# A change to a kernel

A Trainium2 kernel in raw Bass. Each change is traced through the code before it is run; then its result is given, and at the end why.

## The inputs

From the reference program:

~~~python
kernel_name = 'mk_audio_tower_d1_tok_audfeat256_r4_8f0d27'
~~~

The reference program's inputs, by name, type and shape:

~~~text
x: float32 [64, 1, 10240]
L0_tok_conv0_w: float32 [128, 1, 10]
L0_tok_conv0_b: float32 [128]
L0_tok_conv1_w: float32 [128, 128, 8]
L0_tok_conv1_b: float32 [128]
L0_tok_conv2_w: float32 [128, 128, 4]
L0_tok_conv2_b: float32 [128]
L0_tok_conv3_w: float32 [128, 128, 4]
L0_tok_conv3_b: float32 [128]
L0_tok_n0_w: float32 [128]
L0_tok_n0_b: float32 [128]
L0_tok_n1_w: float32 [128]
L0_tok_n1_b: float32 [128]
L0_tok_n2_w: float32 [128]
L0_tok_n2_b: float32 [128]
L0_tok_n3_w: float32 [128]
L0_tok_n3_b: float32 [128]
L0_tok_n4_w: float32 [128]
L0_tok_n4_b: float32 [128]
L0_tok_mlp_w1: float32 [128, 512]
L0_tok_mlp_b1: float32 [512]
L0_tok_mlp_w2: float32 [512, 512]
L0_tok_mlp_b2: float32 [512]
L0_tok_mlp_w3: float32 [512, 1]
L0_tok_mlp_b3: float32 [1]
L0_attn_Q: float32 [8, 32, 64]
L0_attn_K: float32 [8, 32, 64]
L0_attn_VO: float32 [8, 64, 64]
L0_ffn_hl_w: float32 [4, 16, 64]
L0_ffn_hl_b: float32 [4, 16]
L0_ffn_wq: float32 [4, 4, 16, 16]
L0_ffn_wk: float32 [4, 16, 16]
L0_ffn_wv: float32 [4, 16, 16]
L0_ffn_gate_w: float32 [4, 4, 64]
L0_ffn_gate_b: float32 [4, 4]
L0_ffn_ln_g: float32 [16]
L0_ffn_ln_b: float32 [16]
L0_ffn_fc1_w: float32 [16, 16]
L0_ffn_fc1_b: float32 [16]
L0_ffn_fc2_w: float32 [16, 16]
L0_ffn_fc2_b: float32 [16]
L0_ffn_fnorm_g: float32 [16]
L0_ffn_fnorm_b: float32 [16]
L0_ffn_fgate_w: float32 [4, 64]
~~~

## The kernel

This version passes the check below. Parts that the changes do not touch are left out, as marked.

~~~python
from contextlib import ExitStack
import numpy as np
import concourse.bass as bass
from concourse import mybir
F32 = mybir.dt.float32
BF16 = mybir.dt.bfloat16
F32R = mybir.dt.float32r
ALU = mybir.AluOpType
ACT = mybir.ActivationFunctionType
AX = mybir.AxisListType
P = 128
B = 64
# ... lines 13 to 31 left out
def ge(eng, sem, value):
    if not isinstance(value, int) or value > 0:
        eng.wait_ge(sem, value)
def mark(eng, sem):
    eng.sem_inc(sem, 1)
# ... lines 37 to 62 left out
        for entries, at in ((MLP_KEPT, 0), (MLP_RAW, size(MLP_KEPT)), (LATER, size(MLP_KEPT))):
# ... lines 64 to 83 left out
def conv_phase(nc, sem, d, wts, feat, spare):
    with ExitStack() as ph:
# ... lines 86 to 150 left out
        s_poolmark, s_pemark, s_spmark = sem("s_poolmark"), sem("s_pemark"), sem("s_spmark")
# ... lines 152 to 225 left out
        def _(sp):
# ... lines 227 to 236 left out
            with sp.Fori(0, NGRP // 2 - 1) as pair:
                for u in range(2):
                    sp.wait_ge(s_split, pair * 2 + (u + 1))
                    mark(sp, s_spmark)
# ... lines 241 to 243 left out
        def _(pool):
            def edges0(m, buf):
                pool.wait_ge(s_a0free, (m + 1) * NQ)
                mark(pool, s_poolmark)
# ... lines 248 to 254 left out
            def edges(i, t, kind, part):
                pool.wait_ge(s_lo, n12_of(i, t))
                mark(pool, s_poolmark)
# ... lines 258 to 265 left out
            def split(g, u):
# ... lines 267 to 269 left out
                mark(pool, s_poolmark)
                pool.tensor_copy(xs[u][:, HI, :], xw[u][:, :]).then_inc(s_xhi, 1)
                pool.wait_ge(s_xhi, g + 1)
                mark(pool, s_poolmark)
# ... lines 274 to 291 left out
        def _(pe):
# ... lines 293 to 311 left out
            def stat_t(g, sets):
# ... lines 313 to 315 left out
                mark(pe, s_pemark)
# ... lines 317 to 332 left out
            def turn(n, b):
# ... lines 334 to 336 left out
                mark(pe, s_pemark)
# ... lines 338 to 479 left out
        def _(dve):
            done = {}
            def prep(ins, sem=s_prep):
                ins.then_inc(sem, 1)
# ... lines 484 to 488 left out
            prep(dve.tensor_reduce(wmean[:, 0:1], w0[:, :], AX.X, ALU.add))
            prep(dve.tensor_scalar(wmean[:, 0:1], wmean[:, 0:1], 1.0 / C, None, ALU.mult))
# ... lines 491 to 494 left out
            dve.tensor_tensor(gram[:, :], pa[:, 1, 0:P], wmask[:, :], ALU.mult)
            dve.tensor_scalar(selv[:, :], rowsel[:, :], 1.0 / (C - 1), None, ALU.mult)
            dve.tensor_tensor(bc[:, :], cols[:, 0:3], pa[:, 2, 0:3], ALU.subtract)
            prep(dve.tensor_tensor(w0[:, :], w0[:, :], n0w[:, :], ALU.mult))
            def products(g, u):
# ... lines 500 to 502 left out
                dve.tensor_tensor(prod[:, :].rearrange("p (a n) -> p a n", a=2), pa[:, 0:2, :],
                                  xw[u][:, :].rearrange("p (a n) -> p a n", a=2), ALU.mult).then_inc(s_zused, 1)
# ... lines 505 to 509 left out
            def normalise_x(g, u):
                dve.wait_ge(s_tr, g + 1)
                x = xw[u][:, :].rearrange("p (a n) -> p a n", a=G)
                dve.tensor_tensor(x, pa[:, :, 0:CH0], x, ALU.mult).then_inc(s_xn, 1)
# ... lines 514 to 521 left out
            def normalise(i, t, kind, part, n, b):
# ... lines 523 to 527 left out
                dve.scalar_tensor_tensor(yn[b][:, :], y[b][:, :], cols[:, g:g + 1], pr[:, :], ALU.mult,
                                         ALU.mult).then_inc(s_yn, 1)
            def finish(i, t, kind, part, n, b):
                dve.wait_ge(s_yn, n)
                bias = cols[:, COL[kind][1]:COL[kind][1] + 1]
                if kind == "c3":
                    dst = feat[:, (i - 1) * G * T:i * G * T] if isinstance(i, int) else feat[:, bass.ds((i - 1) * (G * T), G * T)]
                    dve.tensor_scalar(dst, yn[b][:, :], bias, 0.0, ALU.add, ALU.max)
                    return
                ge(dve, s_lo, n12_of(i, t) - 1)
                dve.tensor_scalar(act3[:, :], yn[b][:, :], bias, 0.0, ALU.add, ALU.max).then_inc(s_act, 1)
# ... lines 539 to 569 left out
            prep(dve.tensor_tensor(w0[:, :], w0[:, :], n0bw[:, :], ALU.add), s_w0prep)
            prep(dve.tensor_tensor(w0f[:, :, :], w0[:, :].unsqueeze(1).broadcast_to((P, 2, C)),
                                   parity[:, :].unsqueeze(2).broadcast_to((P, 2, C)), ALU.mult), s_w0prep)
# ... lines 573 to 580 left out
            prep(dve.tensor_reduce(m, w[:, :, :], AX.X, ALU.add), s_wprep)
            prep(dve.tensor_scalar(m, m, 1.0 / C, None, ALU.mult), s_wprep)
# ... lines 583 to 601 left out
def mlp_phase(nc, sem, d, wts, feat, imp):
# ... lines 603 to 608 left out
    with ExitStack() as ph:
# ... lines 610 to 686 left out
        def _(dve):
# ... lines 688 to 694 left out
            def body(it, r, has):
# ... lines 696 to 702 left out
                for m in range(KT):
                    if has(2):
                        dve.wait_ge(s_g2, (c - 2) * KT + (m + 1))
                        if m == 0:
                            ge(dve, s_m3, c - 3)
                            dve.tensor_scalar(acc[r % 2][:, :], z2[r % 2][:, m, :], w3[:, m:m + 1], None, ALU.mult).then_inc(s_acc, 1)
                        else:
                            dve.wait_ge(s_acc, (c - 2) * KT + m)
                            dve.scalar_tensor_tensor(acc[r % 2][:, :], z2[r % 2][:, m, :], w3[:, m:m + 1], acc[r % 2][:, :],
                                                     ALU.mult, ALU.add).then_inc(s_acc, 1)
# ... lines 713 to 721 left out
def pool_phase(nc, sem, wts, feat, imp, tok):
    NB = BANK // TN
    NT = B // NB
    with ExitStack() as ph:
        def tmp(name, shape, dt=F32):
            return ph.enter_context(nc.sbuf_tensor("po_" + name, shape, dt))
        ident, upto, before, centre, iota, gb = (wts[n] for n in ("ident", "upto", "before", "centre", "iota", "n4"))
# ... lines 729 to 743 left out
        py = ph.enter_context(nc.psum_tensor("po_py", [P, 2, BANK], F32))
# ... lines 745 to 837 left out
        def _(dve):
# ... lines 839 to 841 left out
            dve.tensor_scalar(imp[:, :], imp[:, :], 1e-5, None, ALU.add).then_inc(s_imp, 1)
# ... lines 843 to 845 left out
            dve.scalar_tensor_tensor(imp[:, :], imp[:, :], float(TN), rsum[:, :], ALU.mult, ALU.mult).then_inc(s_imp, 1)
# ... lines 847 to 850 left out
            def body(it, r, has):
# ... lines 852 to 856 left out
                if has(4):
# ... lines 858 to 860 left out
                    dve.tensor_tensor(yn[r][:, :], cen[r][:, :], pr[:, :], ALU.mult).then_inc(s_norm, 1)
                if has(3):
# ... lines 863 to 866 left out
                    dve.tensor_tensor(diag[:, :, :], ident.unsqueeze(1).broadcast_to((P, XB, P)),
                                      rc[:, :].unsqueeze(2).broadcast_to((P, XB, P)), ALU.mult).then_inc(s_diag, 1)
# ... lines 869 to 877 left out
def layernorm(dve, act, s_v, s_a, count, x, out, work, stat, groups, width, eps):
# ... lines 879 to 881 left out
    def vector():
        dve.tensor_reduce(stat[:, 0, 0:groups], xv, AX.X, ALU.add).then_inc(s_v, 1)
        dve.wait_ge(s_v, count + 1)
        dve.tensor_scalar(stat[:, 0, 0:groups], stat[:, 0, 0:groups], 1.0 / width, None, ALU.mult).then_inc(s_v, 1)
# ... lines 886 to 888 left out
        dve.tensor_reduce(stat[:, 1, 0:groups], wv, AX.X, ALU.add).then_inc(s_v, 1)
# ... lines 890 to 892 left out
        return dve.tensor_tensor(ov, ov, bc(stat[:, 1, 0:groups]), ALU.mult)
# ... lines 894 to 899 left out
D = TN
H1, R1 = 8, 32
NH, NE, DH = 4, 4, 16
def norm_phase(nc, sem, name, tok, xn):
    with ExitStack() as ph:
        work = ph.enter_context(nc.sbuf_tensor(name + "_work", [P, B, D], F32))
# ... lines 906 to 919 left out
def attn_phase(nc, sem, wts, xn, tok):
# ... lines 921 to 927 left out
    with ExitStack() as ph:
# ... lines 929 to 952 left out
        s_pemark, s_poolmark = sem("at_pemark"), sem("at_poolmark")
        s_s, s_max, s_x, s_mT, s_sT, s_exp = (sem("at_" + n) for n in ("s", "max", "x", "mT", "sT", "exp"))
        s_pv, s_cev, s_sum, s_sev, s_rs = (sem("at_" + n) for n in ("pv", "cev", "sum", "sev", "rs"))
        s_y, s_w, s_half, s_add = (sem("at_" + n) for n in ("y", "w", "half", "add"))
# ... lines 957 to 970 left out
        def _(pool):
            pool.tensor_copy(xs[:, :, :], group_of(0)).then_inc(s_xs, 1)
            pool.tensor_copy(xv[0][:, :, :], group_of(0)).then_inc(s_xv, 1)
            def body(it, r, has):
                j, g, gp = it * 8 + r, it * 2 + r // GB, r // GB
                if has(0) and r % GB == 0 and piece_at(it, r, 1) is not None:
                    pool.wait_ge(s_q, g * QP + 1)
                    mark(pool, s_poolmark)
                    pool.tensor_copy(xs[:, :, :], group_of(g + 1)).then_inc(s_xs, 1)
                if has(0) and r % GB == 2 and piece_at(it, r, 1) is not None:
                    ge(pool, s_pv, g * GB)
                    mark(pool, s_poolmark)
                    pool.tensor_copy(xv[1 - gp][:, :, :], group_of(g + 1)).then_inc(s_xv, 1)
                if has(2):
# ... lines 985 to 987 left out
                    mark(pool, s_poolmark)
                    pool.tensor_tensor(h[:, 0:4, :], h[:, 0:4, :], h[:, 4:8, :], ALU.add).then_inc(s_half, 1)
                    pool.wait_ge(s_half, 3 * j - 5)
                    mark(pool, s_poolmark)
                    pool.tensor_tensor(h[:, 0:2, :], h[:, 0:2, :], h[:, 2:4, :], ALU.add).then_inc(s_half, 1)
                    pool.wait_ge(s_half, 3 * j - 4)
                    mark(pool, s_poolmark)
                    pool.tensor_tensor(h[:, 0, :], h[:, 0, :], h[:, 1, :], ALU.add).then_inc(s_half, 1)
                    pool.wait_ge(s_half, 3 * j - 3)
                    mark(pool, s_poolmark)
                    pool.tensor_tensor(t, t, h[:, 0, :], ALU.add).then_inc(s_add, 1)
            steps(pool, B, LAG, 8, body)
        @block.tensor
        def _(pe):
            wts.wait(pe)
            pe.wait_ge(s_prep, 3)
            def piece(g, k):
                if k == 0:
                    pe.wait_ge(s_xs, g + 1)
                    ge(pe, s_qev, g * QP)
                    mark(pe, s_pemark)
# ... lines 1009 to 1098 left out
                if has(0):
                    act.wait_ge(s_x, j + 1)
                    ge(act, s_rs, j - 1)
                    act.activation(mT[:, :], pX[:, 0, :], ACT.Copy, scale=-1.0).then_inc(s_mT, 1)
                if has(0) and piece_at(it, r, 1) is not None:
                    take(g + 1, piece_at(it, r, 1), 1 - gp)
            steps(act, B, LAG, 8, body)
        @block.vector
        def _(dve):
            wts.wait(dve)
            dve.tensor_copy(pick[:, :, :], msel[:, :, :]).then_inc(s_prep, 1)
            dve.memset(mx[:, :], 0.0).then_inc(s_prep, 1)
            dve.memset(ones[:, :, :], 0.0).then_inc(s_prep, 1)
            dve.wait_ge(s_prep, 3)
            for hg in range(HG):
                dve.memset(ones[:, hg, hg:hg + 1], 1.0).then_inc(s_prep, 1)
            def body(it, r, has):
                j = it * 8 + r
                if has(0):
                    dve.wait_ge(s_s, j + 1)
                    dve.tensor_reduce(mx[:, :].rearrange("p (i c) -> p i c", c=R1)[:, :, 0:HG],
                                      pS[:, :, 0:HG * P].rearrange("p i (h u) -> p i h u", h=HG), AX.X, ALU.max).then_inc(s_max, 1)
                if has(2):
                    dve.wait_ge(s_x, j + 1)
                    dve.reciprocal(rs[:, :].rearrange("p (i h) -> p i h", h=HG),
                                   pX[:, 2, :].rearrange("p (i c) -> p i c", c=R1)[:, :, 0:HG]).then_inc(s_rs, 1)
                    dve.wait_ge(s_rs, j - 1)
                    dve.wait_ge(s_y, j - 1)
                    ge(dve, s_add, j - 3)
                    dve.tensor_tensor(yw[r % 2][:, :, :].rearrange("p (c k) e -> p c k e", c=2),
                                      pY[:, :, 0:4 * D].rearrange("p c (k e) -> p c k e", e=D),
                                      rs[:, :].rearrange("p (c k) -> p c k", c=2).unsqueeze(3).broadcast_to((P, 2, 4, D)), ALU.mult).then_inc(s_w, 1)
            steps(dve, B, LAG, 8, body)
def mix_phase(nc, sem, wts, xn, tok, dram):
    GB = BANK // P
    NG = B // GB
    QP = 8
    KX, KSX, KQ, KK, KV = 0, 1, 2, 6, 7
    HP = 32
    WG = D + NH + NH * NE
    LAG = 22
    PREP = 10
    SCALE = float(np.sqrt(DH))
    LINKS, FL = 13, 3
    TP = 4
    GATE = NE * WG
    X1, X2, X3, X4 = 1, 2, 3, 4
    XL, ZL = 6, 5
    with ExitStack() as ph:
        def tmp(name, shape, dt=F32):
            return ph.enter_context(nc.sbuf_tensor("mx_" + name, shape, dt))
        def bank(name, shape):
            return ph.enter_context(nc.psum_tensor("mx_" + name, shape, F32))
        ident, masks, hlw, hlbc, hlb = (wts[n] for n in ("ident", "masks", "hlw", "hlb_col", "hlb"))
        wqk, wv, selg, gateb = (wts[n] for n in ("ffq", "ffv", "selg", "gateb"))
        lng, lnb, fng, fnb = (wts[n] for n in ("lng", "lnb", "fng", "fnb"))
        fc1, fc1b, fc2, fc2b, fgate = (wts[n] for n in ("fc1", "fc1b", "fc2", "fc2b", "fgate"))
        low, high, minus, top_row = (wts["rowc"][:, i:i + 1] for i in range(4))
        wh, wl = (tmp(n, [P, NE + 1, P], F32R) for n in ("wh", "wl"))
        sh, sB = (tmp(n, [P, BANK], F32R) for n in ("sh", "sB"))
        eye = tmp("eye", [P, P], BF16)
        causal, causalT = (tmp(n, [P, NH, NE, P], BF16) for n in ("causal", "causalT"))
        xs = tmp("xs", [P, GB, D])
        TWO = 2 * P
        NP = GB // 2
        xT, sxT = tmp("xT", [P, TWO]), tmp("sxT", [P, BANK])
        qT = [tmp(f"qT{i}", [P, NE, BANK]) for i in range(2)]
        kT = [tmp(f"kT{i}", [P, BANK]) for i in range(2)]
        v1 = [tmp(f"v1_{i}", [P, GB, P]) for i in range(2)]
        mskT = [tmp(f"mskT{i}", [P, BANK]) for i in range(2)]
        mx = tmp("mx", [P, NE, P])
        qA = [tmp(f"qA{i}", [P, NE, P]) for i in range(2)]
        exT = [tmp("exT_first", [P, 2, 2, BANK]), tmp("exT_last", [P, 2, BANK])]
        om = tmp("om", [P, NE, P])
        raw = [tmp(f"raw{i}", [P, GB * NE, WG]) for i in range(2)]
        GR = GB * NH
        rs, gl = tmp("rs", [P, GB * NE, NH]), tmp("gl", [P, GB * NE, NH * NE])
        lg, wg = tmp("lg", [P, GB, NH * NE]), tmp("wg", [P, GB * NE, NH])
        top, tot = tmp("top", [P, GR]), tmp("tot", [P, GR])
        prod, half = tmp("prod", [P, GB, NE, D]), tmp("half", [P, GB, 2, D])
        fg, sqs = tmp("fg", [P, GB, D]), tmp("sqs", [P, GB, D])
        mean, istd = tmp("mean", [P, GR]), tmp("istd", [P, GR])
        resid, mhalf = tmp("resid", [P, D]), tmp("mhalf", [P, 1])
        f = [tmp(f"f{i}", [P, GB, D]) for i in range(2)]
        fT, hr, hT, hxT = (tmp(n, [P, TWO]) for n in ("fT", "hr", "hT", "hxT"))
        ones = tmp("ones", [HP, P])
        hid = [tmp(f"hid{i}", [P, GB, D]) for i in range(2)]
        hsq = tmp("hsq", [P, GB, D])
        hx = [tmp(f"hx{i}", [P, GB, D]) for i in range(2)]
        hmean, hstd = tmp("hmean", [P, GR]), tmp("hstd", [P, GR])
        gr, gt, gtop, gtot = tmp("gr", [P, GB, NH]), tmp("gt", [P, GB, NH]), tmp("gtop", [P, GB]), tmp("gtot", [P, GB])
        pS = bank("pS", [P, NH, BANK])
        pT = bank("pT", [P, NE, P])
        pO = bank("pO", [P, BANK])
        pG = bank("pG", [P, BANK])
        pM = bank("pM", [P, BANK])
        s_prep, s_xs, s_q, s_qev, s_wh, s_wl, s_sh, s_sB = (sem("mx_" + n) for n in ("prep", "xs", "q", "qev", "wh", "wl", "sh", "sB"))
        s_res, s_resid, s_msk = (sem("mx_" + n) for n in ("res", "resid", "msk"))
        s_s, s_max, s_t, s_qa, s_exp = (sem("mx_" + n) for n in ("s", "max", "t", "qa", "exp"))
        s_pv, s_om, s_gl, s_raw = (sem("mx_" + n) for n in ("pv", "om", "gl", "raw"))
        s_pemark, s_poolmark = sem("mx_pemark"), sem("mx_poolmark")
        s_c, s_f, s_e, s_sqs, s_std = (sem("mx_" + n) for n in ("c", "f", "e", "sqs", "std"))
        s_prod, s_half, s_fg = (sem("mx_" + n) for n in ("prod", "half", "fg"))
        s_tp, s_tev, s_tx, s_ty, s_tz = (sem("mx_" + n) for n in ("tp", "tev", "tx", "ty", "tz"))
        s_var, s_hvar, s_hsq, s_hstd, s_hx, s_tg, s_gr, s_ge, s_gm, s_tok, s_dma = (sem("mx_" + n) for n in ("var", "hvar", "hsq", "hstd", "hx", "tg", "gr", "ge", "gm", "tok", "dma"))
        block = ph.enter_context(nc.Block())
        PIECES = {(0, "a"): KX, (0, "b"): KSX, (1, "a"): KQ, (1, "d"): KQ + 1, (2, "a"): KQ + 2, (2, "d"): KQ + 3, (3, "a"): KK, (3, "d"): KV}
        TOKEN = {(12, "d"): X1, (13, "b"): X2, (14, "b"): X3, (23, "b"): X4}
        def piece_at(it, r, slot):
            g = it * 2 + r // GB
            if isinstance(g, int) and g >= NG - 1:
                return None
            return PIECES.get((r % GB, slot))
        def token_at(it, r, has, slot):
            for (lag, at), k in TOKEN.items():
                if at == slot and group_at(it, r, has, lag):
                    return group_at(it, r, has, lag) + (k,)
            return None
        def taken_before(it, r, slot):
            g = it * 2 + r // GB
            if isinstance(g, int) and g >= NG - 1:
                return NG * QP
            return (g + 1) * QP + sum(1 for at in PIECES if at < (r % GB, slot))
        def tokens_before(it, r, slot):
            j = it * 8 + r
            if isinstance(j, int):
                return sum(1 for (lag, at) in TOKEN for h in range(NG) if (GB * h + lag, at) < (j, slot))
            return it * (2 * TP) + sum((r - lag) // GB + (1 if (r - lag) % GB or at < slot else 0) for (lag, at) in TOKEN)
        def count_of(h, k):
            own = next(at for at in TOKEN if TOKEN[at] == k)
            if isinstance(h, int):
                return sum(1 for (lag, at) in TOKEN for i in range(NG) if (GB * i + lag, at) <= (GB * h + own[0], own[1]))
            return h * TP + sum((own[0] - lag) // GB + (1 if (own[0] - lag) % GB or at <= own[1] else 0) for (lag, at) in TOKEN)
        def earlier(it, r, by):
            return it * 2 + (r - by) // GB, (r - by) // GB % 2, (r - by) % GB
        def group_at(it, r, has, lag):
            if not has(lag) or (r - lag) % GB:
                return None
            return it * 2 + (r - lag) // GB, (r - lag) // GB % 2
        def bound(v, top):
            return min(v, top) if isinstance(v, int) else v
        @block.sync
        def _(sp):
            rows = dram.rearrange("b c n -> c b n")
            for h in range(NG):
                sp.wait_ge(s_tok, h + 1)
                sp.dma_start(rows[:, h * GB:(h + 1) * GB, :], tok[:, h * GB:(h + 1) * GB, :]).then_inc(s_dma, 16)
            sp.wait_ge(s_dma, 16 * NG)
        @block.gpsimd
        def _(pool):
            pool.wait_ge(s_prep, 6)
            pool.tensor_copy(xs[:, :, :], xn[:, 0:GB, 0:D]).then_inc(s_xs, 1)
            def inverse(v, first, signal, count):
                mark(pool, s_poolmark)
                pool.tensor_scalar(v[:, :], v[:, :], 1.0 / DH, 1e-8, ALU.mult, ALU.add).then_inc(first, 1)
                pool.wait_ge(first, count + 1)
                mark(pool, s_poolmark)
                pool.tensor_tensor(v[:, :], v[:, :], mhalf[:, 0:1].broadcast_to((P, GR)), ALU.pow).then_inc(signal, 1)
            pool.wait_ge(s_wh, 1)
            mark(pool, s_poolmark)
            pool.tensor_tensor(wl[:, :, :], wqk[:, :, :], wh[:, :, :].bitcast(F32), ALU.subtract).then_inc(s_wl, 1)
            pool.wait_ge(s_wl, 1)
            pool.tensor_scalar(wl[:, :, :], wl[:, :, :].bitcast(F32), high, None, ALU.mult).then_inc(s_wl, 1)
            def parts(g):
                pool.wait_ge(s_qev, g * QP + KSX + 1)
                mark(pool, s_poolmark)
                pool.tensor_scalar(sh[:, :], sxT[:, :], low, None, ALU.mult).then_inc(s_sh, 1)
                pool.wait_ge(s_sh, g + 1)
                mark(pool, s_poolmark)
                pool.tensor_tensor(sB[:, :], sh[:, :].bitcast(F32), sxT[:, :], ALU.add).then_inc(s_sB, 1)
            parts(0)
            def mixture(g, gp):
                pool.wait_ge(s_c, g * LINKS + 10)
                mark(pool, s_poolmark)
                pool.tensor_tensor(prod[:, :, :, :].rearrange("p b e (n d) -> p (b e) n d", d=DH),
                                   raw[gp][:, :, 0:D].rearrange("p k (n d) -> p k n d", d=DH),
                                   wg[:, :, :].unsqueeze(3).broadcast_to((P, GB * NE, NH, DH)), ALU.mult).then_inc(s_prod, 1)
                pool.wait_ge(s_prod, g + 1)
                mark(pool, s_poolmark)
                pool.tensor_tensor(half[:, :, :, :], prod[:, :, 0:2, :], prod[:, :, 2:4, :], ALU.add).then_inc(s_half, 1)
                pool.wait_ge(s_half, 2 * g + 1)
                mark(pool, s_poolmark)
                pool.tensor_tensor(half[:, :, 0, :], half[:, :, 0, :], half[:, :, 1, :], ALU.add).then_inc(s_half, 1)
                pool.wait_ge(s_half, 2 * g + 2)
                mark(pool, s_poolmark)
                pool.tensor_tensor(fg[:, :, :], half[:, :, 0, :], resid[:, :].unsqueeze(1).broadcast_to((P, GB, D)), ALU.add).then_inc(s_fg, 1)
            def affine(h, hp):
                pool.wait_ge(s_ty, h + 1)
                mark(pool, s_poolmark)
                v = hx[hp][:, :, :].rearrange("p b (n d) -> p (b n) d", d=DH)
                pool.tensor_tensor(v, v, fng.unsqueeze(1).broadcast_to((P, GR, DH)), ALU.mult).then_inc(s_hx, 1)
                pool.wait_ge(s_hx, h * 2 + 1)
                mark(pool, s_poolmark)
                pool.tensor_tensor(v, v, fnb.unsqueeze(1).broadcast_to((P, GR, DH)), ALU.add).then_inc(s_hx, 1)
            def gated(h, hp):
                pool.wait_ge(s_tz, (h + 1) * ZL)
                mark(pool, s_poolmark)
                v = hx[hp][:, :, :].rearrange("p b (n d) -> p (b n) d", d=DH)
                pool.tensor_tensor(v, v, gt[:, :, :].rearrange("p b n -> p (b n)").unsqueeze(2).broadcast_to((P, GR, DH)), ALU.mult).then_inc(s_gm, 1)
                pool.wait_ge(s_gm, h + 1)
                mark(pool, s_poolmark)
                b = h * GB
                t = tok[:, b:b + GB, :] if isinstance(b, int) else tok[:, bass.ds(b, GB), :]
                pool.tensor_tensor(t, t, hx[hp][:, :, :], ALU.add).then_inc(s_tok, 1)
            def body(it, r, has):
                g = it * 2 + r // GB
                if has(0) and r % GB == 0 and piece_at(it, r, "a") is not None:
                    pool.wait_ge(s_q, g * QP + 1)
                    mark(pool, s_poolmark)
                    b = (g + 1) * GB
                    src = xn[:, b:b + GB, 0:D] if isinstance(b, int) else xn[:, bass.ds(b, GB), 0:D]
                    pool.tensor_copy(xs[:, :, :], src).then_inc(s_xs, 1)
                if has(0) and r % GB == 0 and piece_at(it, r, "a") is not None:
                    parts(g + 1)
                late = group_at(it, r, has, 20)
                if late:
                    affine(*late)
                late = group_at(it, r, has, 8)
                if late:
                    mixture(*late)
# ... lines 1319 to 1325 stand in the diff
                late = group_at(it, r, has, 18)
                if late:
                    pool.wait_ge(s_tx, (late[0] + 1) * XL)
                    inverse(hstd, s_hvar, s_hstd, late[0])
            steps(pool, B, LAG, 8, body)
        @block.tensor
        def _(pe):
            wts.wait(pe)
            pe.wait_ge(s_prep, 5)
            def mask(table, n):
                if n % 2 == 0:
                    mark(pe, s_pemark)
                for c in range(NH):
                    r = (c + n) % NH
                    rows, cols = slice(r * HP, (r + 1) * HP), slice(c * HP, (c + 1) * HP)
                    pe.matmul(pS[cols, n, :], eye[rows, rows], table[rows, n, :, :].rearrange("p e t -> p (e t)"), start=True, stop=False)
            def pair(t, p):
                return t[:, 2 * p:2 * p + 2, :].rearrange("p b d -> p (b d)")
            def piece(g, k, gp):
                if k == KX:
                    pe.wait_ge(s_xs, g + 1)
                    ge(pe, s_qev, g * QP)
                    mark(pe, s_pemark)
                    for p in range(NP):
                        m = pe.transpose(pM[:, p * P:(p + 1) * P], pair(xs, p), ident[:, :])
                else:
                    pe.wait_ge(s_qev, g * QP + k)
                    mark(pe, s_pemark)
                    if k == KSX:
                        for h in range(2):
                            m = pe.matmul(pM[:, :].rearrange("p (q h s) -> p q h s", h=2, s=P)[:, :, h, :], hlw[:, h, :],
                                          xT[:, :].rearrange("p (q s) -> p q s", s=P), start=True, stop=True)
                    elif k == KV:
                        for b in range(GB):
                            m = pe.matmul(pM[:, b * P:(b + 1) * P], sxT[:, b * P:(b + 1) * P], wv[:, :], start=True, stop=True)
                    else:
                        i = NE if k == KK else k - KQ
                        pe.wait_ge(s_sB, g + 1)
                        pe.matmul(pM[:, :], wh[:, i, :], sB[:, :], start=True, stop=False)
                        m = pe.matmul(pM[:, :], wl[:, i, :], sB[:, :], start=False, stop=True)
                m.then_inc(s_q, 1)
            piece(0, KX, 0)
            pe.wait_ge(s_qev, 1)
            for n in range(NH):
                m = pe.matmul(pM[:, n * DH:(n + 1) * DH], xT[:, n // 2 * P:(n // 2 + 1) * P], hlw[:, n % 2, n * HP:n * HP + DH], start=True, stop=True)
# ... lines 1371 to 1375 left out
            def token(h, hp, k):
                if k == X1:
                    pe.wait_ge(s_f, (h + 1) * FL)
# ... lines 1379 to 1382 left out
                mark(pe, s_pemark)
# ... lines 1384 to 1471 left out
            def body(it, r, has):
# ... lines 1473 to 1475 left out
                at = group_at(it, r, has, 24)
# ... lines 1477 to 1482 left out
                if has(3):
                    pe.wait_ge(s_om, j - 2)
                    ge(pe, s_raw, j - 3)
                    if group_at(it, r, has, 25):
                        pe.wait_ge(s_gr, group_at(it, r, has, 25)[0] + 1)
# ... lines 1488 to 1510 left out
        def _(act):
# ... lines 1512 to 1514 left out
            def heads_of(t):
                return t[:, :, :].rearrange("p b (n c) -> p b n c", c=HP)[:, :, :, 0:DH]
            def take(g, k, gp):
                act.wait_ge(s_q, g * QP + (k + 1))
                if k == KX:
                    act.activation(xT[:, :], pM[:, 0:TWO], ACT.Copy).then_inc(s_qev, 1)
                elif k == KSX:
                    ge(act, s_msk, g)
                    act.activation(sxT[:, :], pM[:, :], ACT.Identity, bias=hlbc[:, 0:1]).then_inc(s_qev, 1)
                elif k == KK:
                    act.activation(kT[gp][:, :], pM[:, :], ACT.Identity, bias=minus).then_inc(s_qev, 1)
                elif k == KV:
                    act.activation(heads_of(v1[gp]), heads_of(pM[:, :].rearrange("p (b n) -> p b n", n=P)), ACT.Copy).then_inc(s_qev, 1)
                else:
                    act.activation(qT[gp][:, k - KQ, :], pM[:, :], ACT.Copy).then_inc(s_qev, 1)
            for k in range(QP):
                take(0, k, 0)
            def through_pM(it, r, has, slot):
                if has(0) and piece_at(it, r, slot) is not None:
                    take(it * 2 + r // GB + 1, piece_at(it, r, slot), 1 - r // GB)
                at = token_at(it, r, has, slot)
                if at:
                    h, hp, k = at
                    act.wait_ge(s_tp, count_of(h, k))
                    if k == X1:
                        ge(act, s_tx, (h - 1) * XL + 1)
                        act.activation(fT[:, :], pM[:, 0:TWO], ACT.Copy).then_inc(s_tev, 1)
                    elif k == X2:
                        act.activation(hr[:, :], pM[:, 0:TWO], ACT.Relu, bias=fc1b[:, 0:1]).then_inc(s_tev, 1)
                    elif k == X3:
                        ge(act, s_ty, h - 1)
                        act.activation(hid[hp][:, :, :].rearrange("p b n -> p (b n)"), pM[:, 0:GB * D], ACT.Copy).then_inc(s_tev, 1)
                    else:
                        act.activation(hxT[:, :], pM[:, 0:TWO], ACT.Copy).then_inc(s_tev, 1)
            def body(it, r, has):
                j, g, gp = it * 8 + r, it * 2 + r // GB, r // GB
                at = group_at(it, r, has, 18)
                if at:
                    act.wait_ge(s_tx, at[0] * XL + 5)
                    act.activation(hsq[:, :, :], hid[at[1]][:, :, :], ACT.Square).then_inc(s_hsq, 1)
                at = group_at(it, r, has, 25)
                if at:
                    act.wait_ge(s_tz, at[0] * ZL + 2)
                    act.activation(gt[:, :, :], gt[:, :, :], ACT.Exp).then_inc(s_ge, 1)
                at = group_at(it, r, has, 8)
# ... lines 1560 to 1566 stand in the diff
                if has(2):
                    act.wait_ge(s_s, 2 * j + 1)
                    ge(act, s_pv, j - 2)
                    act.activation(exT[1][:, :, :], pS[:, 2:4, :], ACT.Exp, scale=SCALE).then_inc(s_exp, 1)
                through_pM(it, r, has, "a")
                if has(3):
                    g3, gp3, b3 = earlier(it, r, 3)
                    act.wait_ge(s_gl, j - 2)
                    if b3 == 0:
                        ge(act, s_prod, g3 - 1)
                    act.activation(raw[gp3][:, b3 * NE:(b3 + 1) * NE, :], pG[:, 0:NE * WG].rearrange("p (e w) -> p e w", e=NE),
                                   ACT.Copy).then_inc(s_raw, 1)
                at = group_at(it, r, has, 24)
                if at:
                    act.wait_ge(s_tg, at[0] + 1)
                    act.activation(gr[:, :, :].rearrange("p b n -> p (b n)"), pG[:, GATE:GATE + GB * NH], ACT.Copy).then_inc(s_gr, 1)
                if has(1):
                    act.wait_ge(s_s, 2 * j + 2)
                    act.activation(exT[0][:, (r - 1) % 2, :, :], pS[:, 0:2, :], ACT.Exp, scale=SCALE).then_inc(s_exp, 1)
                through_pM(it, r, has, "b")
                through_pM(it, r, has, "d")
            steps(act, B, LAG, 8, body)
        @block.vector
        def _(dve):
            wts.wait(dve)
            blocks = (P, NE, P)
            dve.tensor_copy(eye[:, :], ident[:, :]).then_inc(s_prep, 1)
            for k, table in enumerate((causal, causalT)):
                dve.tensor_copy(table[:, :, :, :], masks[:, k * NH:(k + 1) * NH, :].unsqueeze(2).broadcast_to((P, NH, NE, P))).then_inc(s_prep, 1)
            dve.memset(mx[:, :, :], 0.0).then_inc(s_prep, 1)
            dve.memset(mhalf[:, :], -0.5).then_inc(s_prep, 1)
            dve.memset(ones[:, :], 1.0).then_inc(s_prep, 1)
            for t in v1:
                dve.memset(t[:, :, :], 0.0).then_inc(s_prep, 1)
            dve.wait_ge(s_prep, PREP - 2)
            for t in v1:
                dve.memset(t[:, :, :].rearrange("p b (n c) -> p b n c", c=HP)[:, :, :, DH:DH + 1], 1.0).then_inc(s_prep, 1)
            dve.wait_ge(s_prep, PREP)
            dve.wait_ge(s_res, 1)
            dve.tensor_tensor(resid[:, :], pM[:, 0:D], hlb[:, :], ALU.add).then_inc(s_resid, 1)
            def zeros(g, gp):
                dve.wait_ge(s_qev, g * QP + KSX + 1)
                ge(dve, s_om, (g - 1) * GB)
                dve.tensor_scalar(mskT[gp][:, :], sxT[:, :], 0.0, top_row, ALU.not_equal, ALU.max).then_inc(s_msk, 1)
            zeros(0, 0)
            lv = lg[:, :, :].rearrange("p b (n f) -> p (b n) f", n=NH)
            fv = fg[:, :, :].rearrange("p b (n d) -> p (b n) d", d=DH)
            sv = sqs[:, :, :].rearrange("p b (n d) -> p (b n) d", d=DH)
            def link(g, k, ins):
                ins.then_inc(s_c, 1)
                dve.wait_ge(s_c, g * LINKS + k)
            def flink(g, k, ins):
                ins.then_inc(s_f, 1)
                dve.wait_ge(s_f, g * FL + k)
            def over(a, width):
                return a[:, :].unsqueeze(2).broadcast_to((P, GR, width))
            def logits(g, gp):
                dve.wait_ge(s_raw, (g + 1) * GB)
                link(g, 1, dve.reciprocal(rs[:, :, :], raw[gp][:, :, D:D + NH]))
                link(g, 2, dve.tensor_tensor(gl[:, :, :].rearrange("p k (n f) -> p k n f", n=NH),
                                             raw[gp][:, :, D + NH:WG].rearrange("p k (n f) -> p k n f", n=NH),
                                             rs[:, :, :].unsqueeze(3).broadcast_to((P, GB * NE, NH, NE)), ALU.mult))
                link(g, 3, dve.tensor_reduce(lg[:, :, :], gl[:, :, :].rearrange("p (b e) k -> p b k e", e=NE), AX.X, ALU.add))
            def logits_top(g, gp):
                link(g, 4, dve.tensor_tensor(lg[:, :, :], lg[:, :, :], gateb[:, :].unsqueeze(1).broadcast_to((P, GB, NH * NE)), ALU.add))
                link(g, 5, dve.tensor_reduce(top[:, :], lv, AX.X, ALU.max))
                link(g, 6, dve.tensor_tensor(lv, lv, over(top, NE), ALU.subtract))
            def gates(g, gp):
                dve.wait_ge(s_e, g + 1)
                link(g, 7, dve.tensor_reduce(tot[:, :], lv, AX.X, ALU.add))
                link(g, 8, dve.reciprocal(tot[:, :], tot[:, :]))
                link(g, 9, dve.tensor_tensor(lv, lv, over(tot, NE), ALU.mult))
                link(g, 10, dve.tensor_tensor(wg[:, :, :].rearrange("p (b e) n -> p b e n", e=NE),
                                              lg[:, :, :].rearrange("p b (n e) -> p b e n", n=NH),
                                              rs[:, :, :].rearrange("p (b e) n -> p b e n", e=NE), ALU.mult))
            def centred(g, gp):
                dve.wait_ge(s_fg, g + 1)
                link(g, 11, dve.tensor_reduce(mean[:, :], fv, AX.X, ALU.add))
                link(g, 12, dve.scalar_tensor_tensor(fv, over(mean, DH), -1.0 / DH, fv, ALU.mult, ALU.add))
            def spread_of(g, gp):
                dve.wait_ge(s_sqs, g + 1)
                link(g, 13, dve.tensor_reduce(istd[:, :], sv, AX.X, ALU.add))
            def scaled(g, gp):
                dve.wait_ge(s_std, g + 1)
                flink(g, 1, dve.tensor_tensor(fv, fv, over(istd, DH), ALU.mult))
                flink(g, 2, dve.tensor_tensor(fv, fv, lng.unsqueeze(1).broadcast_to((P, GR, DH)), ALU.mult))
                flink(g, 3, dve.tensor_tensor(f[gp][:, :, :].rearrange("p b (n d) -> p b n d", d=DH), fg[:, :, :].rearrange("p b (n d) -> p b n d", d=DH),
                                              lnb.unsqueeze(1).unsqueeze(1).broadcast_to((P, GB, NH, DH)), ALU.add))
            hv = [t[:, :, :].rearrange("p b (n d) -> p (b n) d", d=DH) for t in hid]
            def chain(signal, count, ins):
                ins.then_inc(signal, 1)
                dve.wait_ge(signal, count)
            def shown(h, hp):
                dve.wait_ge(s_tev, count_of(h, X2))
                chain(s_tx, h * XL + 1, dve.scalar_tensor_tensor(hT[:, :], fT[:, :], 0.0, hr[:, :], ALU.not_equal, ALU.mult))
            def second(h, hp):
                dve.wait_ge(s_tev, count_of(h, X3))
                chain(s_tx, h * XL + 2, dve.scalar_tensor_tensor(hid[hp][:, :, :], f[hp][:, :, :], 0.0, hid[hp][:, :, :], ALU.not_equal, ALU.mult))
                chain(s_tx, h * XL + 3, dve.tensor_tensor(hid[hp][:, :, :], hid[hp][:, :, :], f[hp][:, :, :], ALU.add))
            def hidden_mean(h, hp):
                chain(s_tx, h * XL + 4, dve.tensor_reduce(hmean[:, :], hv[hp], AX.X, ALU.add))
                chain(s_tx, h * XL + 5, dve.scalar_tensor_tensor(hv[hp], over(hmean, DH), -1.0 / DH, hv[hp], ALU.mult, ALU.add))
            def hidden_spread(h, hp):
                dve.wait_ge(s_hsq, h + 1)
                chain(s_tx, h * XL + 6, dve.tensor_reduce(hstd[:, :], hsq[:, :, :].rearrange("p b (n d) -> p (b n) d", d=DH), AX.X, ALU.add))
            def hidden_scaled(h, hp):
                dve.wait_ge(s_hstd, h + 1)
                ge(dve, s_tok, h - 1)
                chain(s_ty, h + 1, dve.tensor_tensor(hx[hp][:, :, :].rearrange("p b (n d) -> p (b n) d", d=DH), hv[hp], over(hstd, DH), ALU.mult))
            def gate_logits(h, hp):
                dve.wait_ge(s_gr, h + 1)
                chain(s_tz, h * ZL + 1, dve.tensor_reduce(gtop[:, :], gr[:, :, :], AX.X, ALU.max))
                ge(dve, s_gm, h)
                chain(s_tz, h * ZL + 2, dve.tensor_tensor(gt[:, :, :], gr[:, :, :], gtop[:, :].unsqueeze(2).broadcast_to((P, GB, NH)), ALU.subtract))
            def gate_share(h, hp):
                dve.wait_ge(s_ge, h + 1)
                chain(s_tz, h * ZL + 3, dve.tensor_reduce(gtot[:, :], gt[:, :, :], AX.X, ALU.add))
                chain(s_tz, h * ZL + 4, dve.reciprocal(gtot[:, :], gtot[:, :]))
                chain(s_tz, h * ZL + 5, dve.tensor_tensor(gt[:, :, :], gt[:, :, :], gtot[:, :].unsqueeze(2).broadcast_to((P, GB, NH)), ALU.mult))
            def body(it, r, has):
                j, gp = it * 8 + r, r // GB
                def on(lag, work):
                    at = group_at(it, r, has, lag)
                    if at:
                        work(*at)
                def highest(slot):
                    dve.wait_ge(s_s, 2 * j + slot + 1)
                    ns = slice(2 * slot, 2 * slot + 2)
                    dve.tensor_reduce(mx[:, :, :].rearrange("p e (n c) -> p n e c", c=HP)[:, ns, :, DH],
                                      pS[:, ns, :].rearrange("p n (e t) -> p n e t", e=NE), AX.X, ALU.max).then_inc(s_max, 1)
                if has(1):
                    g1, gp1, b1 = earlier(it, r, 1)
                    dve.wait_ge(s_t, j)
                    dve.tensor_tensor(qA[(r - 1) % 2][:, :, :], qT[gp1][:, :, b1 * P:(b1 + 1) * P], pT[:, :, :], ALU.add).then_inc(s_qa, 1)
                if has(0):
# ... lines 1702 to 1708 stand in the diff
                on(16, second)
                on(25, gate_share)
                if has(0):
                    highest(1)
                if has(2):
                    g2, gp2, b2 = earlier(it, r, 2)
                    dve.wait_ge(s_pv, j - 1)
# ... lines 1716 to 1724 stand in the diff
                    zeros(it * 2 + r // GB + 1, 1 - gp)
            steps(dve, B, LAG, 8, body)
def ffn_all(nc, sem, wts, tok, out):
    with ExitStack() as ph:
        xn = ph.enter_context(nc.sbuf_tensor("f_xn", [P, B, D], F32))
        norm_phase(nc, sem, "n2", tok, xn)
        mix_phase(nc, sem, wts, xn, tok, out)
def window_layout(x):
    xp = np.pad(x[:, 0, :], ((0, 0), (PAD0, PAD0)), mode="reflect")
    rows = np.zeros((P, NGRP, GX), dtype=x.dtype)
    for j in range(JW):
        for k in range(K0):
            first = j * S0 + k
            v = xp[:, first:first + JW * S0 * (CH0 - 1) + 1:JW * S0]
            v = v.reshape(B, L3, CH0 // L3).transpose(0, 2, 1)
            rows[WROWS * j + k] = v.reshape(NGRP, GX)
        rows[WROWS * j + K0] = 1.0
        rows[WROWS * j + ONE] = 1.0
    return rows
def conv0_layout(w, b):
    out = np.zeros((P, C), dtype=w.dtype)
    for j in range(JW):
        out[WROWS * j:WROWS * j + K0] = w[:, 0, :].T
        out[WROWS * j + K0] = b
    return out
def window_masks():
    m = np.zeros((P, P), dtype=np.float32)
    band = P // G
    sel = np.zeros((P, band), dtype=np.float32)
    lift = np.zeros((P, P), dtype=np.float32)
    for j in range(JW):
        r = slice(WROWS * j, WROWS * j + WIN)
        m[r, r] = 1.0
        sel[r, j] = 1.0
        lift[j::band, WROWS * j:WROWS * j + ONE] = 1.0
        lift[JW::band, WROWS * j + ONE] = 1.0
    floor = np.full(P, EPS, dtype=np.float32)
    floor[JW::band] = 1.0
    return m, sel, lift, floor
def host_inputs(a):
# ... lines 1765 to 1808 left out
    at = np.arange(D) // DH * 32 + np.arange(D) % DH
    one = np.arange(NH) * 32 + DH
    twice = (at, at + DH)
# ... lines 1812 to 1819 left out
    out["rowc"][at + DH, 0] = -1.0
# ... lines 1821 to 1829 left out
    for n in range(NH):
        rows = slice(32 * n, 32 * n + DH)
        for e in range(NE):
            for part in (rows, slice(32 * n + DH, 32 * n + 2 * DH)):
                qk[part, e, rows] = ffn["wq"][n, e].T
            first = D + NH + n * NE
            selg[rows, e, first:first + NE] = ffn["gate_w"][n, :, e * DH:(e + 1) * DH].T
        for part in (rows, slice(32 * n + DH, 32 * n + 2 * DH)):
# ... lines 1838 to 1842 left out
    for n in ("fc1", "fc2"):
        out[n] = heads(np.broadcast_to(ffn[n + "_w"].T, (2 * NH, DH, DH)))
# ... lines 1845 to 1852 left out
        def sem(name):
            for engine in ("pemark", "poolmark", "spmark"):
                if name.endswith(engine):
                    if engine not in marks:
                        marks[engine] = ctx.enter_context(nc.semaphore(engine))
                    return marks[engine]
            return ctx.enter_context(nc.semaphore(name))
# ... lines 1860 to 1886 left out
~~~

## The check

Each version is built for the chip and then run in the instruction-level simulator with its race detector on. The run must end, and the outputs must be finite and agree with the reference within bounds. A version can fail by a data race, a semaphore race, a deadlock, NaN or inf, wrong values, a read of memory that it has not written, or a refusal by the build. The simulator fills memory that was never written with NaN and refuses most reads of bytes that still belong to an earlier tile.

## Change 1, to the kernel above

~~~diff
--- before.py
+++ after.py
@@ -1319,7 +1319,7 @@
                 late = group_at(it, r, has, 25)
                 if late:
                     gated(*late)
-                late = group_at(it, r, has, 10)
+                late = group_at(it, r, has, 11)
                 if late:
                     pool.wait_ge(s_c, late[0] * LINKS + 13)
                     inverse(istd, s_var, s_std, late[0])
@@ -1560,7 +1560,7 @@
                 if at:
                     act.wait_ge(s_c, at[0] * LINKS + 6)
                     act.activation(lg[:, :, :], lg[:, :, :], ACT.Exp).then_inc(s_e, 1)
-                at = group_at(it, r, has, 10)
+                at = group_at(it, r, has, 11)
                 if at:
                     act.wait_ge(s_c, at[0] * LINKS + 12)
                     act.activation(sqs[:, :, :], fg[:, :, :], ACT.Square).then_inc(s_sqs, 1)
@@ -1702,7 +1702,9 @@
                     highest(0)
                 on(8, gates)
                 on(17, hidden_mean)
-                on(10, spread_of)
+                on(12, scaled)
+                on(10, centred)
+                on(11, spread_of)
                 on(18, hidden_spread)
                 on(14, shown)
                 on(7, logits_top)
@@ -1716,9 +1718,7 @@
                     ge(dve, s_gl, j - 2)
                     dve.tensor_tensor(om[:, :, :], pO[:, :].rearrange("p (e s) -> p e s", e=NE),
                                       mskT[gp2][:, b2 * P:(b2 + 1) * P].unsqueeze(1).broadcast_to(blocks), ALU.mult).then_inc(s_om, 1)
-                on(9, centred)
                 on(6, logits)
-                on(11, scaled)
                 on(19, hidden_scaled)
                 on(24, gate_logits)
                 if has(0) and r % GB == 1 and piece_at(it, r, "a") is not None:
~~~

### Trace

1. Hunks in order.
   - Pool: `inverse(istd, s_var, s_std, ...)` moves from lag 10 to lag 11, still behind `s_c >= late[0] * LINKS + 13`. It touches `istd`, `s_var`, `s_std`.
   - Act: the Square of `fg` into `sqs` moves from lag 10 to 11, behind `s_c >= at[0] * LINKS + 12`. It touches `sqs`, `s_sqs`.
   - Vector, first place: `on(10, spread_of)` becomes `on(12, scaled)`, `on(10, centred)`, `on(11, spread_of)`.
   - Vector, second place: `on(9, centred)` and `on(11, scaled)` leave; `on(6, logits)` stays where it was. Semaphores: `s_c`, `s_f`. No shape, bank or allocation changes.

2. Steps and groups. `GB = BANK // P`; a bank holds 512 fp32, so GB = 4. `group_at` fires for a lag when `(r - lag) % GB` is 0, so group h meets lag L at step j = 4h + L.
   - Group 0 now runs logits at 6, logits_top at 7, gates at 8, centred at 10, spread_of at 11, scaled at 12.
   - Group 1 runs logits at 10, logits_top at 11, gates at 12.
   - Before the change, centred(0) was at 9 and spread_of(0) at 10.

3. Does the square still see centred data? Act at step 11 waits for `s_c >= 12`, the count that `link(g, 12, ...)` gives after centring. `spread_of` then waits `s_sqs >= g + 1`. For group 0 the chain is the same as before, one step later.

4. Does scaled(0) at step 12 still precede the next writer of `fg`? Pool's mixture(1) at step 12 writes `fg` after `s_c >= 1 * LINKS + 10` = 23. Vector issues gates(1), which raises that count, before `on(12, scaled)` in the same body. So mixture(1) could start its multiply while scaled(0) still uses `fg`. Its last operation writes `fg` after only `s_prod` and `s_half`, neither tied to `s_f`. That is a possible race, provided step 12 is reached.

5. The counter itself. `link` does `ins.then_inc(s_c, 1)` and then `dve.wait_ge(s_c, g * LINKS + k)`. With LINKS = 13, the wait equals the running total only if the 13 links of group g-1 all come before link 1 of group g. The question is whether the new order keeps that.

   Vector by hand:
   - step 6, logits(0): `s_c` 1, 2, 3
   - step 7, logits_top(0): 4, 5, 6
   - step 8, gates(0): 7 to 10
   - step 9: no link, since centred has moved
   - step 10, centred(0): 11, 12; `on(11, spread_of)` does not fire, as (2 - 11) % 4 = 3
   - step 10, later in the same body, `on(6, logits)` fires for group 1.

6. Is step 10 reached with its inputs ready? centred(0) needs `s_fg >= 1`, from mixture(0) at step 8 on `s_c >= 10`, which gates(0) gives. logits(1) needs `s_raw >= 8`; the eighth raw copy is Act's lag-3 work at step 10, behind `s_gl >= 8`. The lag-2 `om` work that feeds it stands before logits in the Vector body. The PE lines that raise `s_gl` are left out, but the diff leaves them alone.

7. logits(1) then runs `link(g, 1, dve.reciprocal(rs...))`. The increment takes `s_c` from 12 to 13. The wait asks for 1 * 13 + 1 = 14. The missing increment is link 13 of group 0, in `spread_of(0)`, which Vector issues at step 11, behind this very wait. Every printed increment of `s_c` is in `link`, on this queue. Vector therefore waits on itself, whatever the schedule. In the old order spread_of(0) stood earlier in step 10, so the count was 13 before logits(1) and 14 after its first link.

8. What else does the false 13 let through? Pool at step 11 waits `s_c >= 13` and has no other wait left since mixture(0), so it passes on the reciprocal's increment. It runs `tensor_scalar` on `istd` before `spread_of(0)` has written it. Those bytes may hold data from an earlier phase or NaN; the layout is left out, so it is unsettled whether the simulator objects there.

9. A middle or last trip is never reached; the same shortfall would recur at each step 4g + 6. The race of step 4 is not reached either.

10. Weighing. The certain fault is Vector's wait for 14 with `s_c` at 13 in step 10, after which the other engines stall behind it. The early read of `istd` is a side effect that could be reported first if those bytes count as unwritten, and ranks second. The forecast is a hang.

Verdict before the run: it deadlocks (chance of passing: 2 in 100).

### Result

The version read memory that it had not written, or went out of bounds.

~~~text
RuntimeError: Attempt to read data for sbuf tensor mx_istd (id: 143) accessed memory that's potentially conflicting with
  - ml_z2_0 (line 611, 
~~~

## Trying a fix

Step 8: the message, cut after `ml_z2_0 (line 611, `, reports a read of `mx_istd` (id 143) over that earlier tensor, Pool's early `inverse`, on step 7's miscount. Link 13 needs a counter matching its new order: `s_f`. Step 4's `fg` race needs `scaled` before `gates`.

~~~diff
--- before.py
+++ after.py
@@ -1140,5 +1140,5 @@
     PREP = 10
     SCALE = float(np.sqrt(DH))
-    LINKS, FL = 13, 3
+    LINKS, FL = 12, 4
     TP = 4
     GATE = NE * WG
@@ -1322,5 +1322,5 @@
                 late = group_at(it, r, has, 11)
                 if late:
-                    pool.wait_ge(s_c, late[0] * LINKS + 13)
+                    pool.wait_ge(s_f, late[0] * FL + 1)
                     inverse(istd, s_var, s_std, late[0])
                 late = group_at(it, r, has, 18)
@@ -1646,10 +1646,10 @@
             def spread_of(g, gp):
                 dve.wait_ge(s_sqs, g + 1)
-                link(g, 13, dve.tensor_reduce(istd[:, :], sv, AX.X, ALU.add))
+                flink(g, 1, dve.tensor_reduce(istd[:, :], sv, AX.X, ALU.add))
             def scaled(g, gp):
                 dve.wait_ge(s_std, g + 1)
-                flink(g, 1, dve.tensor_tensor(fv, fv, over(istd, DH), ALU.mult))
-                flink(g, 2, dve.tensor_tensor(fv, fv, lng.unsqueeze(1).broadcast_to((P, GR, DH)), ALU.mult))
-                flink(g, 3, dve.tensor_tensor(f[gp][:, :, :].rearrange("p b (n d) -> p b n d", d=DH), fg[:, :, :].rearrange("p b (n d) -> p b n d", d=DH),
+                flink(g, 2, dve.tensor_tensor(fv, fv, over(istd, DH), ALU.mult))
+                flink(g, 3, dve.tensor_tensor(fv, fv, lng.unsqueeze(1).broadcast_to((P, GR, DH)), ALU.mult))
+                flink(g, 4, dve.tensor_tensor(f[gp][:, :, :].rearrange("p b (n d) -> p b n d", d=DH), fg[:, :, :].rearrange("p b (n d) -> p b n d", d=DH),
                                               lnb.unsqueeze(1).unsqueeze(1).broadcast_to((P, GB, NH, DH)), ALU.add))
             hv = [t[:, :, :].rearrange("p b (n d) -> p (b n) d", d=DH) for t in hid]
@@ -1701,7 +1701,7 @@
                 if has(0):
                     highest(0)
+                on(12, scaled)
                 on(8, gates)
                 on(17, hidden_mean)
-                on(12, scaled)
                 on(10, centred)
                 on(11, spread_of)
~~~

Centring now ends `s_c` at 12 per group before the next group's link 1. Vector issues spread and scaling in `s_f` order, 1 then 2 to 4, and Pool waits for exactly the spread. With `scaled` before `gates`, the next mixture starts after `fg` is free. The shared constants renumber the printed waits. The remaining risk is a left-out PE line: `token` X1 at lag 12 now waits for work in the same step, probably late enough in PE's body. Chance of passing: 86 in 100.

The patched version passed the check.

The run confirms the patched order and counts in the simulator; the patched version was not run on a chip. It cures the fault: with `LINKS` 12 and `FL` 4, each counter's totals follow the order in which Vector issues the work that raises it. Placing `scaled` before `gates` was not tested alone. It gives up overlap, since all of the next mixture waits for `scaled`; a wait on `s_f` before Pool writes `fg` would also do. The placing of token X1 in PE's body was a guess from lines that are left out; the passing run shows only that its wait does not deadlock there.

## Why change 1 failed

The deciding rule comes from the code: a partial total on a shared counter names a producer only while the increments it counts come before the others. Before the change, `on(10, spread_of)` stood ahead of `on(6, logits)` in the same body, so Pool's total meant a finished reduce.

A chip would be harmed: by the code, Pool transforms stale bytes and Vector waits for ever (not run).

The trace in hindsight. Steps 5 to 7 are right, and step 8 reached the reported read. The failure is step 8's closing, "it is unsettled whether the simulator objects there", and step 10's ranking of the hang first. The check states that never-written memory is NaN and that most reads of bytes that still belong to an earlier tile are refused, so a first read of `istd` is bad under either layout. Only the exact report depended on the unseen layout.

Step 10 also ranked Vector's stall first because it was certain, not because it would be reported first. A stall shows only once no engine can move, and Pool still had work: the read.

Step 4's second fault was a real gap in the order of `gates` and `scaled`, though no run reported it. The patched version closes it by issuing `scaled(0)` before gates(1), so the count that starts mixture(1) comes after the last use of `fg` by group 0.

To carry over. When work that increments a shared counter is moved past other increments of it, recount every waiter on every engine. Where one engine stalls on a short count, follow what the others can still execute before calling the result a hang.
